# A change to a kernel

A Trainium2 kernel in raw Bass. Each change is traced through the code before it is run; then its result is given, and at the end why.

## The inputs

From the reference program:

~~~python
kernel_name = 'mk_gnn_preln_d2_gnn_r16_4a58ac'
~~~

The reference program's inputs, by name, type and shape:

~~~text
x: float32 [5000, 64]
src: int32 [165000]
dst: int32 [165000]
edge_attr_64: float32 [165000, 64]
edge_weight: float32 [165000]
L0_gnn_encW: float32 [64, 64]
L0_gnn_encb: float32 [64]
L0_gnn_eencW: float32 [64, 64]
L0_gnn_eencb: float32 [64]
L0_gnn_convW1: float32 [4, 64, 128]
L0_gnn_convb1: float32 [4, 128]
L0_gnn_convLnG: float32 [4, 128]
L0_gnn_convLnB: float32 [4, 128]
L0_gnn_convW2: float32 [4, 128, 64]
L0_gnn_convb2: float32 [4, 64]
L0_gnn_t: float32 [4]
L0_gnn_normG: float32 [4, 64]
L0_gnn_normB: float32 [4, 64]
L0_gnn_linW: float32 [64, 64]
L0_gnn_linb: float32 [64]
~~~

## The kernel

This version passes the check below. Parts that the changes do not touch are left out, as marked.

~~~python
from contextlib import ExitStack
import concourse.bass as bass
from concourse import mybir
F32 = mybir.dt.float32
BF16 = mybir.dt.bfloat16
I32 = mybir.dt.int32
ALU = mybir.AluOpType
ACT = mybir.ActivationFunctionType
AX_X = mybir.AxisListType.X
P = 128
N, D, E, L = 5000, 64, 165000, 4
D2 = 2 * D
NT = N // 125
NPAD = P * NT
K = 12
W = P * K
NW = 54
HALF = NW * W
EPAD = 2 * HALF
GT = 4
NG = K // GT
GC = GT * P
B_REAL = E - HALF - (NW - 1) * W
B_PARTS = B_REAL // K
# ... lines 25 to 36 left out
ACCS = 8
# ... lines 38 to 40 left out
class Chain:
    def __init__(self, eng, sem, base=0):
        self.eng, self.sem, self.base, self.n = eng, sem, base, 0
    def __call__(self, ins):
        self.n += 1
        ins.then_inc(self.sem, 1)
        self.eng.wait_ge(self.sem, self.base + self.n)
def gnn(nc, x, src, dst, edge_attr, edge_weight, encW, encb, eencW, eencb, W1, b1, lnG, lnB, W2, b2,
        t, normG, normB, linW, linb, out):
    def dram(name, shape, dt=F32):
        return nc.dram_tensor(name, shape, dt).ap()
    src_flat = dram("src_flat", [EPAD])
    wgt_flat = dram("wgt_flat", [EPAD])
    dst_tab = dram("dst_tab", [TILES + 1, CTILE])
    run_pen = dram("run_pen", [EPAD + 16], BF16)
    cnt_tab = dram("cnt_tab", [NPAD])
# ... lines 57 to 62 stand in the diff
        def sb(name, shape, dt=F32, ctx=whole):
            return ctx.enter_context(nc.sbuf_tensor(name, shape, dt))[tuple([slice(None)] * len(shape))]
        def sem(name):
            return whole.enter_context(nc.semaphore(name))
        ident = sb("ident", [P, P])
        ones = sb("ones", [P, P])
        attrW = sb("attrW", [P, P])
# ... lines 70 to 76 left out
        h_cur = sb("h_cur", [P, NT, D])
# ... lines 78 to 90 left out
        ps = [whole.enter_context(nc.psum_tensor(f"ps{i}", [P, 512], F32))[:, :] for i in range(8)]
        with ExitStack() as c:
# ... lines 93 to 110 left out
            before = sb("before", [P, NT], F32, c)
# ... lines 112 to 127 left out
            cleared, pool_made, id_made = sem("cleared"), sem("pool_made"), sem("id_made")
            in_dst, in_src, in_wgt, in_par, in_x, in_enc, in_bfirst = (
                sem(f"in_{n}") for n in ("dst", "src", "wgt", "par", "x", "enc", "bfirst"))
            in_prev, tdiag_ok, in_cnt, in_cpen = (sem(n) for n in ("in_prev", "tdiag_ok", "in_cnt", "in_cpen"))
            assert TILES == 3 * 512
            out_tabs, out_dst, out_pen, out_cnt = (
                sem(f"out_{n}") for n in ("tabs", "dst", "pen", "cnt"))
            dst_f, src_f, pen_f, tlast_ps, bcnt_ok, bcnt_ps, tiles_ok, cnt_ok = (
                sem(f"has_{n}") for n in ("dstf", "srcf", "penf", "tlastps", "bcnt", "bcntps", "tiles", "cnt"))
            tlast_sb, xnT_ps, xnT_sb, enc_ps, enc_sb = (
                sem(f"has_{n}") for n in ("tlastsb", "xnTps", "xnTsb", "encps", "encsb"))
            g_cleared, norm_v, norm_a, norm_g = (sem(n) for n in ("g_cleared", "norm_v", "norm_a", "norm_g"))
            RG = 2
            in_rows = [sem(f"in_rows{i}") for i in range(RG)]
            set_step = sem("set_step")
            node_ok, signs_ok = sem("node_ok"), sem("signs_ok")
            N_CLEAR = 6
            SIGNED = range(17, NT)
            with nc.Block() as block:
                @block.sync
                def _(sp):
                    real = (P - 1) * FLAT
                    for n, (dest, flat, done, pads, count) in enumerate((
# ... lines 151 to 155 left out
                        if n == 0:
                            sp.wait_ge(g_cleared, 1)
                            sp.dma_start(h_cur[0:N // NT, :, :].rearrange("p t d -> p (t d)"),
                                         x.rearrange("(p t) d -> p (t d)", t=NT)).then_inc(in_x, 16)
# ... lines 160 to 175 left out
                    sp.dma_start(cpen_b[:, :], run_pen[HALF:HALF + 1].unsqueeze(0)).then_inc(in_cpen, 16)
                    for k in range(NC_CHUNK):
                        sp.wait_ge(enc_sb, k + 1)
                        sp.dma_start(h_tab.rearrange("(p t) d -> p t d", t=NT)[:, k * CT:(k + 1) * CT, :],
                                     h_cur[:, k * CT:(k + 1) * CT, :]).then_inc(out_tabs, 16)
                    sp.wait_ge(cnt_ok, 1)
                    sp.dma_start(cnt_tab.rearrange("(p t) -> p t", t=NT), cnt_r[:, :]).then_inc(out_cnt, 16)
                    sp.wait_ge(out_cnt, 16)
# ... lines 184 to 186 left out
                    sp.wait_ge(out_tabs, 16 * (1 + 2 + ACCS + NC_CHUNK))
                @block.gpsimd
                def _(g):
                    g.iota(node_i[:, :], [[1, NT]], 0, NT).then_inc(pool_made, 1)
                    g.iota(win_i[:, :], [[W, NW]], HALF, 0).then_inc(pool_made, 1)
                    g.dma_start(b_first_i[:, :], dst[HALF:HALF + 1].partition_broadcast(P)).then_inc(in_bfirst, 16)
                    g.memset(h_cur[:, :, :], 0.0).then_inc(g_cleared, 1)
# ... lines 194 to 221 left out
                def _(a):
                    a.wait_ge(cleared, N_CLEAR)
                    a.dma_start(attrW[0:D, 0:D], eencW).then_inc(in_par, 16)
                    a.dma_start(attrW[D:D2, D:D2], eencW).then_inc(in_par, 16)
# ... lines 226 to 235 left out
                    for dest, v in ((nGs, normG), (nBs, normB)):
                        a.dma_start(dest[:, 0:L - 1, :].rearrange("p l d -> p (l d)"),
                                    v[1:L, :].rearrange("l d -> (l d)").partition_broadcast(P)).then_inc(in_par, 16)
                        a.dma_start(dest[:, L - 1, :], v[0, :].partition_broadcast(P)).then_inc(in_par, 16)
# ... lines 240 to 254 left out
                    for k in range(NC_CHUNK):
                        for half in range(2):
# ... lines 257 to 259 left out
                            a.activation(xnT[:, half, :], ps[4 + half][0:D, :], ACT.Relu).then_inc(xnT_sb, 1)
                    a.wait_ge(in_par, 16 * 17)
                @block.tensor
                def _(pe):
# ... lines 264 to 288 left out
                    pe.matmul(ps[0][:, 0:1], ones[:, :], b_cnt[:, :], start=True, stop=True).then_inc(bcnt_ps, 1)
                @block.vector
                def _(v):
# ... lines 292 to 304 left out
                    v.tensor_tensor(tdiag[:, :, :], ends.broadcast_to([P, CPART, P]),
                                    ident.unsqueeze(1).broadcast_to([P, CPART, P]), ALU.mult).then_inc(tdiag_ok, 1)
                    for i in range(3):
                        v.wait_ge(tlast_ps, i + 1)
                        v.tensor_copy(tlast_b[:, i * 512:(i + 1) * 512], ps[1 + i][:, :]).then_inc(tlast_sb, 1)
# ... lines 310 to 314 left out
                    for n in range(SIGNED[0]):
                        link(v.tensor_scalar(junk[:, :], tlast_b[:, :], node[:, n:n + 1], None, ALU.is_le, ALU.add,
                                             accum_out=cnt_t[:, n:n + 1]))
                        if n == 0:
                            v.wait_ge(in_x, 16)
# ... lines 320 to 357 left out
                    v.wait_ge(in_cpen, 16)
# ... lines 359 to 377 left out
                    link(v.tensor_scalar(cnt_t[:, :], cnt_t[:, :], float(ZROW), None, ALU.add))
                    link(v.tensor_copy(last_idx[:, :], cnt_t[:, :]))
        with ExitStack() as c:
# ... lines 381 to 386 stand in the diff
            u = [sb(f"u{i}", [P, W], F32, c) for i in range(2)]
            lg = [sb(f"lg{i}", [P, W], F32, c) for i in range(2)]
            runmax = sb("runmax", [P, W], F32, c)
            segmax = sb("segmax", [P, W], F32, c)
            ex = sb("ex", [P, W + 1], F32, c)
            uex = sb("uex", [P, W], F32, c)
            den = [sb(f"den{i}", [P, W], F32, c) for i in range(2)]
            num = [sb(f"num{i}", [P, W], F32, c) for i in range(2)]
            st_all = sb("st_all", [P, 2, 2, K, D2], F32, c)
# ... lines 396 to 423 left out
            xg_in = [[sem(f"xg_in{i}_{gr}") for gr in range(NG)] for i in range(2)]
            ea_in, idx_in, rp_in, st_out = (
                [sem(f"{n}{i}") for i in range(2)] for n in ("ea_in", "idx_in", "rp_in", "st_out"))
            z_ps, u_ok, l_ok, diff_ok, ex_ok, max_ok, sums_ok, back_ps, back_sb = (
                sem(n) for n in ("z_ps", "u_ok", "l_ok", "diff_ok", "ex_ok", "max_ok", "sums_ok", "back_ps", "back_sb"))
            dve_step, node_step, centre_step, den_ok, tcur_ok, gather_go = (
                sem(n) for n in ("dve_step", "node_step", "centre_step", "den_ok", "tcur_ok", "gather_go"))
            carry_ok, prow_ps, pold_in, pdiff_ok, pexp_ok, pnew_ok, patched = (
                sem(n) for n in ("carry_ok", "prow_ps", "pold_in", "pdiff_ok", "pexp_ok", "pnew_ok", "patched"))
            dn_in = [sem(f"dn_in{i}") for i in range(MC)]
            hin_ok, hinT_ps, hinT_sb, y_ps, ysum_ok, yroot_ok, y_ok, yT_ps, zT_sb, o_ps = (
                sem(n) for n in ("hin_ok", "hinT_ps", "hinT_sb", "y_ps", "ysum_ok", "yroot_ok", "y_ok", "yT_ps", "zT_sb",
                                 "o_ps"))
# ... lines 437 to 442 stand in the diff
            with nc.Block() as block:
# ... lines 444 to 457 stand in the diff
                        for h in range(2):
                            sp.dma_start(rp[b][h * D:(h + 1) * D, :], run_pen[bass.ds(h * HALF + w * W, W + 1)]
                                         .partition_broadcast(D)).then_inc(rp_in[b], 16)
                    sums_v = sums[0:EPAD, :].rearrange("(h w p k) c -> h w p (k c)", h=2, w=NW, p=P)
                    def store(g, w, b):
                        sp.wait_ge(back_sb, BU * (g + 1) + BS0)
# ... lines 464 to 494 stand in the diff
                        sp.dma_start(sums[bass.ds(last, 1), :], pnew.rearrange("p a d -> p (a d)")).then_inc(patched, 16)
# ... lines 496 to 506 stand in the diff
                    def window(g, i, l, b):
                        g_.wait_ge(idx_in[b], 32 * (l * PAIRS + i + 1))
                        g_.sem_inc(gather_go, 1)
                        for k in range(K):
                            if k % GT == 0:
                                g_.wait_ge(z_ps, NG * g + k // GT + 1 - NG * 2 + Z0)
                                g_.sem_inc(gather_go, 1)
                            for h in range(2):
                                g_.indirect_dma_start(xg[b][:, k, h, :], None, h_tab[:, :], bass.IndirectOffsetOnAxis(
                                    ap=idx[b][:, h, k:k + 1], axis=0)).then_inc(xg_in[b][k // GT], 16)
                    g_.sem_inc(ha_ok, 1)
                    with g_.Fori(0, L) as l:
                        g_.wait_ge(tab_out, 16 * MC * l + 16)
                        g_.sem_inc(gather_go, 1)
# ... lines 521 to 523 left out
                        g_.wait_ge(patched, 16 * (l + 1))
                        g_.sem_inc(gather_go, 1)
                        for t_ in range(NT):
                            g_.indirect_dma_start(dn[:, t_, :], None, sums[:, :], bass.IndirectOffsetOnAxis(
                                ap=last_idx[:, t_:t_ + 1], axis=0)).then_inc(dn_in[t_ // MT], 16)
                        for k in range(MC):
                            cs = slice(k * MT, (k + 1) * MT)
                            g_.wait_ge(hn_ok, MC * l + k + 1)
                            g_.sem_inc(gather_go, 1)
                            g_.tensor_tensor(h_cur[:, cs, :], h_cur[:, cs, :],
                                             ncur[:, 0:1, :].broadcast_to([P, MT, D]), ALU.mult
                                             ).then_inc(gain_ok, 1)
                            g_.wait_ge(gain_ok, MC * l + k + 1)
                            g_.sem_inc(gather_go, 1)
                            g_.tensor_tensor(h_cur[:, cs, :], h_cur[:, cs, :],
                                             ncur[:, 1:2, :].broadcast_to([P, MT, D]), ALU.add
                                             ).then_inc(ha_ok, 1)
                @block.tensor
# ... lines 542 to 549 stand in the diff
                                for h in range(2):
                                    ins = pe.matmul(ps[6 + (NG * b + gr) % 2][h * D:(h + 1) * D, j * P:(j + 1) * P],
                                                    ea[b][:, h, gr * GT + j, :], ident[:, :], start=True, stop=True)
                            ins.then_inc(at_ps, 1)
# ... lines 554 to 560 stand in the diff
                                                xg[b][:, gr * GT + j, :, :].rearrange("p h d -> p (h d)"), ident[:, :],
                                                start=False, stop=True, skip_group_check=True)
                            ins.then_inc(z_ps, 1)
                    def back(g, b):
                        for r in range(BU):
                            gr, s_ = r % NG, r // NG
                            if r == 0:
                                pe.wait_ge(den_ok, g + 1)
                            if r == NG:
                                pe.wait_ge(sums_ok, g + 1 + S0)
                            pe.wait_ge(back_sb, BU * g + r + 1 - 3 + BS0)
                            sum_v = (den, num)[s_][b].rearrange("c (p k) -> c k p", k=K)
                            for j in range(GT):
# ... lines 574 to 588 stand in the diff
                        pe.wait_ge(back_sb, BU * (g0 + NW) + BS0)
                        for j in range(4):
                            ins = pe.matmul(ps[3][0:1, j * P:(j + 1) * P], carry[:, j:j + 1], ident[:, :],
                                            start=True, stop=True)
                        ins.then_inc(prow_ps, 1)
                        pe.wait_ge(u_ok, NG * (g0 + NW) + U0)
                        base = MC * l
                        for k in range(MC + 1):
                            if k < MC:
                                pe.wait_ge(hin_ok, base + k + 1)
                                for j in range(MT):
                                    dest = ps[0][0:D, j * P:(j + 1) * P]
                                    pe.matmul(dest, h_cur[:, k * MT + j, :], ident[:, :], start=True, stop=False)
                                    ins = pe.matmul(dest, hin[:, j, :], ident[:, :], start=False, stop=True)
                                ins.then_inc(hinT_ps, 1)
                            if k:
                                pe.wait_ge(y_ok, base + k)
                                for j in range(MT):
                                    ins = pe.transpose(ps[3][:, j * P:(j + 1) * P], y[:, j, :], ident[:, :])
                                ins.then_inc(yT_ps, 1)
                            if k < MC:
                                pe.wait_ge(hinT_sb, base + k + 1)
                                for j in range(MT):
                                    ins = pe.matmul(ps[6 + k % 2][:, j * P:(j + 1) * P],
                                                    hinT[:, j * P:(j + 1) * P], W1c[:, :], start=True, stop=True)
                                ins.then_inc(y_ps, 1)
                            if k:
                                pe.wait_ge(zT_sb, base + k)
                                if k > 1:
                                    pe.wait_ge(x_ok, base + k - 1)
                                for j in range(MT):
# ... lines 620 to 625 stand in the diff
                    a.sem_inc(at_sb, A0)
                    a.sem_inc(l_ok, L0)
# ... lines 628 to 638 stand in the diff
                        for gr in range(NG):
                            a.wait_ge(z_ps, NG * g + gr + 1 + Z0)
                            a.activation(u[b].rearrange("c (p k) -> c k p", k=K)[:, gr * GT:(gr + 1) * GT, :],
                                         ps[gr].rearrange("c (k p) -> c k p", p=P), ACT.Relu, bias=attrB[:, 0:1]
                                         ).then_inc(u_ok, 1)
                        a.wait_ge(u_ok, NG * (g + 1) + U0)
                        a.activation(lg[b][:, :], u[b][:, :], ACT.Identity, bias=tcur[:, 1:2], scale=tcur[:, 0:1]
                                     ).then_inc(l_ok, 1)
                    def empty(g, i, l, b):
                        a.wait_ge(st_out[b], 32 * (l * PAIRS + i) + 32)
                        for r in range(BU):
                            gr, s_ = r % NG, r // NG
                            a.wait_ge(back_ps, BU * g + r + 1 + BP0)
                            a.activation(st[b].rearrange("p h k c -> p k h c")[:, gr * GT:(gr + 1) * GT, :,
                                                                               s_ * D:(s_ + 1) * D],
                                         ps[3 + r % 3].rearrange("p (k h c) -> p k h c", k=GT, h=2), ACT.Copy
                                         ).then_inc(back_sb, 1)
# ... lines 656 to 674 stand in the diff
                        a.wait_ge(pdiff_ok, l + 1)
                        a.activation(pdiff[:, :, :], pdiff[:, :, :], ACT.Exp, scale=-1.0).then_inc(pexp_ok, 1)
                        base = MC * l
                        for k in range(MC + 3):
                            if k < MC:
                                a.wait_ge(hinT_ps, base + k + 1)
                                a.activation(hinT[0:D, :], ps[0][0:D, :], ACT.Copy).then_inc(hinT_sb, 1)
                            if 0 < k <= MC:
# ... lines 683 to 685 left out
                                a.activation(zT[:, :], ps[3][:, :], ACT.Relu, scale=lncur[:, 0:1], bias=lncur[:, 1:2]
# ... lines 687 to 703 left out
                                a.activation(xroot[:, k % 2, :], xroot[:, k % 2, :], ACT.Sqrt, scale=1.0 / D, bias=ln_eps[:, 0:1]
                                             ).then_inc(xroot_ok, 1)
                            if k > 2:
# ... lines 707 to 712 stand in the diff
                    v.sem_inc(sums_ok, S0)
                    STEPS = 6
                    def window(g, w, i, l, b):
                        link = Chain(v, dve_step, g * STEPS)
                        v.wait_ge(l_ok, g + 1 + L0)
                        link(v.tensor_tensor_scan(runmax[:, :], rp[b][:, 0:W], lg[b][:, :], carry[:, 0:1],
                                                  ALU.min, ALU.max))
                        v.tensor_tensor_scan(segmax[:, ::-1], rp[b][:, 1:W + 1][:, ::-1], runmax[:, ::-1], -BIG,
# ... lines 721 to 723 left out
                        v.tensor_copy(wmax[:, bass.ds(w, 1)], segmax[:, 0:1])
                        v.tensor_tensor(ex[:, 1:W + 1], segmax[:, :], lg[b][:, :], ALU.subtract).then_inc(diff_ok, 1)
# ... lines 726 to 750 left out
                    with v.Fori(0, L) as l:
# ... lines 752 to 764 left out
                        v.tensor_scalar(tcur[:, 1:2], tcur[:, 0:1], EPS, None, ALU.mult).then_inc(tcur_ok, 1)
# ... lines 766 to 813 left out
        with ExitStack() as c:
            TW = 2 * K
            TB = 8
# ... lines 817 to 827 left out
            flat = sb("flat", [P, K, 2], F32, c)
# ... lines 829 to 832 left out
            tri = sb("tri", [P, P], F32, c)
            djunk = sb("djunk", [P, P], F32, c)
            trash_i = sb("trash_i", [P, 1], I32, c)
            trash = sb("trash", [P, 1], F32, c)
            hT = sb("hT", [D, 2, MT * P], F32, c)
            squares = sb("squares", [P, MT, D], BF16, c)
            froot = sb("froot", [P, 2, MT], F32, c)
            fmean = sb("fmean", [P, MT], F32, c)
# ... lines 841 to 856 stand in the diff
            ROUNDS = TW // ACCS
            PAIRS = NW // 2
            with nc.Block() as block:
                @block.sync
                def _(sp):
                    split = sp.value_load(patch_i[0:1, 1:2], min_val=0, max_val=N - 1)
                    heads = run_head[0:EPAD, :].rearrange("(h w p k) d -> h w p (k d)", h=2, w=NW, p=P)
                    def load_heads(w, b):
                        sp.wait_ge(hdT_ps, NG * w - NG + HP0)
                        for h in range(2):
                            sp.dma_start(hd[b][:, h, :, :].rearrange("p k d -> p (k d)"), heads[h, w]).then_inc(hd_in[b], 16)
                    def load_lists(w, b):
                        sp.wait_ge(scan_ok, w + 1)
                        for h in range(2):
                            sp.dma_start(rp[b][h * D:(h + 1) * D, :], run_pen[bass.ds(h * HALF + w * W, W)]
                                         .partition_broadcast(D)).then_inc(run_in[b], 16)
                        sp.wait_ge(tgt_ok, w + 1)
                        sp.sem_inc(load_go, 1)
                        for h in range(2):
                            piece = bass.ds(h * HALF + w * W, W)
                            for dest, lst in ((sf, src_flat), (wl, wgt_flat)):
                                sp.dma_start(dest[b][:, h, :], lst[piece].rearrange("(p k) -> p k", k=K)).then_inc(ls_in[b], 16)
                            sp.dma_start(srcB[b][:, h, :], src_flat[bass.ds(h * HALF + w * W, W)]
# ... lines 880 to 895 stand in the diff
                    with sp.Fori(1, PAIRS) as i:
                        for b in range(2):
                            load_heads(2 * i + b, b)
# ... lines 899 to 905 left out
                    sp.wait_ge(tab_sum, ACCS)
                    sp.dma_start(out.rearrange("(p t) d -> p (t d)", t=NT),
                                 xin[0:N // NT, :, :].rearrange("p t d -> p (t d)")).then_inc(out_ok, 16)
                    sp.wait_ge(out_ok, 16)
                @block.gpsimd
                def _(g_):
                    g_.sem_inc(landed, 1)
                    g_.iota(trash_i[:, :], [[1, 1]], TRASH, 1).then_inc(ftrash, 1)
                    g_.wait_ge(fclr, 2)
                    g_.affine_select(out=tri[:, :], in_=tri[:, :], compare_op=ALU.is_gt, fill=0.0, base=0,
                                     pattern=[[-1, P]], channel_multiplier=1).then_inc(ftri, 1)
                    for t_ in range(NT):
                        if t_ % MT == 0:
                            g_.wait_ge(fh_ok, t_ // MT + 1)
                        g_.indirect_dma_start(run_head[:, :], bass.IndirectOffsetOnAxis(
# ... lines 921 to 934 stand in the diff
                                ap=tgt[b][:, t_:t_ + 1], axis=0), vm[b][:, t_, :], None,
                                compute_op=ALU.add).then_inc(added[i], 16)
                    scatter(0, 0, first=True)
                    with g_.Fori(1, PAIRS) as i:
# ... lines 939 to 942 left out
                def _(pe):
                    pe.sem_inc(merged_ps, MP0)
                    pe.sem_inc(hdT_ps, HP0)
                    pe.sem_inc(gh_ps, GP0)
                    for k in range(MC):
                        s_ = k % 2
                        if k > 1:
                            pe.wait_ge(fT_sb, k - 1)
                        for j in range(MT):
                            ins = pe.transpose(ps[s_][0:D, j * P:(j + 1) * P], h_cur[:, k * MT + j, :], ident[:, :])
                        ins.then_inc(fT_ps, 1)
                        pe.wait_ge(fT_sb, k + 1)
                        if k > 1:
                            pe.wait_ge(fo_ok, k - 1)
# ... lines 957 to 959 left out
                        ins.then_inc(fo_ps, 1)
                    pe.wait_ge(fo_ok, MC)
                    def forward(w, i, b):
                        pe.wait_ge(hd_in[b], 32 * (i + 1))
                        for gr in range(NG):
                            pe.wait_ge(hdT_sb, NG * w + gr + 1 - NG + HS0)
                            for j in range(GT):
                                for h in range(2):
                                    ins = pe.matmul(ps[HBANK[gr]][h * D:(h + 1) * D, j * P:(j + 1) * P],
                                                    hd[b][:, h, gr * GT + j, :], ident[:, :], start=True, stop=True)
                            ins.then_inc(hdT_ps, 1)
                    def merge(w, b):
                        pe.wait_ge(scan_ok, w + 1 + SC0)
                        for gr in range(NG):
                            pe.wait_ge(gh_sb, NG * w + gr + 1 - NG + GS0)
# ... lines 975 to 979 left out
                        for q in range(NB):
                            slot = (NB * b + q) % 2
                            pe.wait_ge(gh_sb, NG * w + q + 1 + GS0)
                            pe.wait_ge(eq_ok, NB * w + q + 1)
                            pe.wait_ge(v_sb, NB * w + q + 1 - 2 + V0)
                            for j in range(TB):
                                t_ = q * TB + j
                                ins = pe.matmul(ps[MBANK[slot]][:, j * D:(j + 1) * D], eqw[:, q, j, :],
                                                gh[b][:, t_ // 2, t_ % 2, :], start=True, stop=True)
                            ins.then_inc(merged_ps, 1)
# ... lines 990 to 999 left out
                def _(a):
                    a.sem_inc(v_sb, V0)
                    a.sem_inc(hdT_sb, HS0)
                    a.sem_inc(gh_sb, GS0)
                    for k in range(MC + 1):
                        if k < MC:
                            a.wait_ge(fT_ps, k + 1)
                            if k > 1:
                                a.wait_ge(fo_ps, k - 1)
                            a.activation(hT[:, k % 2, :], ps[k % 2][0:D, :], ACT.Copy).then_inc(fT_sb, 1)
# ... lines 1010 to 1018 left out
                    def heads(w, i, b):
# ... lines 1020 to 1022 left out
                        for gr in range(NG):
                            a.wait_ge(hdT_ps, NG * w + gr + 1 + HP0)
                            a.activation(hdT[b].rearrange("c (p k) -> c k p", k=K)[:, gr * GT:(gr + 1) * GT, :],
                                         ps[HBANK[gr]].rearrange("c (k p) -> c k p", p=P), ACT.Copy).then_inc(hdT_sb, 1)
                    def rows(w, b):
                        a.wait_ge(merged_ps, NB * (w - 1) + MP0)
                        for gr in range(NG):
                            a.wait_ge(gh_ps, NG * w + gr + 1 + GP0)
                            a.activation(gh[b].rearrange("p k h d -> p (k h d)")[:, gr * 512:(gr + 1) * 512],
                                         ps[GBANK[gr]][:, :], ACT.Copy).then_inc(gh_sb, 1)
                        a.wait_ge(landed, w + 1)
                        for q in range(NB):
                            a.wait_ge(merged_ps, NB * w + q + 1 + MP0)
                            a.activation(vm[b].rearrange("p t d -> p (t d)")[:, q * 512:(q + 1) * 512],
                                         ps[MBANK[(NB * b + q) % 2]][:, :], ACT.Copy).then_inc(v_sb, 1)
                    heads(0, 0, 0)
                    with a.Fori(0, PAIRS - 1) as i:
# ... lines 1040 to 1043 left out
                    heads(NW - 1, PAIRS - 1, 1)
                    rows(NW - 2, 0)
                    rows(NW - 1, 1)
                @block.vector
                def _(v):
                    v.sem_inc(tgt_ok, T0)
# ... lines 1050 to 1060 stand in the diff
                    for k in range(MC + 1):
                        if k:
                            v.wait_ge(fc_ok, k)
                        if k < MC:
                            cs = slice(k * MT, (k + 1) * MT)
                            v.wait_ge(fo_ps, k + 1)
                            v.tensor_tensor(xin[:, cs, :], xin[:, cs, :],
                                            ps[2 + k % 2][:, 0:MT * D].rearrange("p (t d) -> p t d", d=D), ALU.add
                                            ).then_inc(fo_ok, 1)
                            v.wait_ge(fo_ok, k + 1)
                            link(v.tensor_reduce(fmean[:, :], xin[:, cs, :], AX_X, ALU.add))
                            link(v.tensor_scalar(fmean[:, :], fmean[:, :], 1.0 / D, None, ALU.mult))
                            v.tensor_tensor(h_cur[:, cs, :], xin[:, cs, :], fmean.unsqueeze(2).broadcast_to([P, MT, D]),
                                            ALU.subtract).then_inc(fc_ok, 1)
                        if k:
# ... lines 1076 to 1080 left out
                            v.tensor_scalar(h_cur[:, cs, :], h_cur[:, cs, :], 0.0, None, ALU.max).then_inc(fh_ok, 1)
                    v.wait_ge(ftri, 1)
                    MS = TW + 4
                    def spread(w, b):
                        v.wait_ge(hdT_sb, NG * (w + 1) + HS0)
                        v.wait_ge(gh_ps, NG * (w - 1) + GP0)
# ... lines 1087 to 1089 left out
                    def targets(w, i, b):
                        link = Chain(v, m_step, w * MS)
                        v.wait_ge(ls_in[b], 96 * (i + 1))
                        for t_ in range(TW):
                            k, h = t_ // 2, t_ % 2
                            q = t_ // TB
                            if t_ % TB == 0:
                                v.wait_ge(merged_ps, NB * (w - 1) + q + 1 + MP0)
                            row = srcB[b][:, h, :].rearrange("p (e k) -> p k e", k=K)[:, k, :]
                            ins = v.tensor_scalar(eqw[:, q, t_ % TB, :], row, sf[b][:, h, k:k + 1],
                                                  wl[b][:, h, k:k + 1], ALU.is_equal, ALU.mult)
                            if t_ % TB == TB - 1:
                                ins.then_inc(eq_ok, 1)
                            link(v.scalar_tensor_tensor(out=djunk[:, :], in0=row, scalar=sf[b][:, h, k:k + 1], in1=tri[:, :],
                                                        op0=ALU.is_equal, op1=ALU.mult, accum_out=dup[:, t_:t_ + 1]))
                        v.wait_ge(landed, w + 1)
                        srcs = flat.rearrange("p k h -> p (k h)")
                        v.tensor_copy(flat[:, :, :], sf[b].rearrange("p h k -> p k h"))
                        link(v.tensor_scalar(dup[:, :], dup[:, :], 1.0, None, ALU.min))
                        link(v.tensor_scalar(move[:, :], srcs, -1.0, trash[:, 0:1], ALU.mult, ALU.add))
                        link(v.tensor_tensor(move[:, :], move[:, :], dup[:, :], ALU.mult))
# ... lines 1111 to 1117 stand in the diff
                    with v.Fori(1, PAIRS) as i:
                        spread(2 * i, 0)
                        targets(2 * i, i, 0)
                        spread(2 * i + 1, 1)
                        targets(2 * i + 1, i, 1)
                    for i in range(ACCS):
                        v.wait_ge(tab_in[i % 2], 16 * (i // 2 + 1))
                        v.tensor_tensor(xin[:, :, :], xin[:, :, :], tabs[i % 2][:, :, :], ALU.add).then_inc(tab_sum, 1)
# ... lines 1126 to 1148 left out
~~~

## The check

Each version is built for the chip and then run in the instruction-level simulator with its race detector on. The run must end, and the outputs must be finite and agree with the reference within bounds. A version can fail by a data race, a semaphore race, a deadlock, NaN or inf, wrong values, a read of memory that it has not written, or a refusal by the build. The simulator fills memory that was never written with NaN and refuses most reads of bytes that still belong to an earlier tile.

## Change 1, to the kernel above

~~~diff
--- before.py
+++ after.py
@@ -57,6 +57,7 @@
     h_tab = dram("h_tab", [NPAD, D])
     sums = dram("sums", [EPAD + P, D2])
     run_head = dram("run_head", [EPAD + NPAD, D])
+    enc_tab = dram("enc_tab", [NW, P, W])
     acc = [dram(f"acc{i}", [NPAD + P, D]) for i in range(ACCS)]
     ZROW = EPAD
     with ExitStack() as whole:
@@ -381,6 +382,7 @@
             xg = [sb(f"xg{i}", [P, K, 2, D], F32, c) for i in range(2)]
             ea = [sb(f"ea{i}", [P, 2, K, D], F32, c) for i in range(2)]
             at = sb("at", [P, NG, GC], F32, c)
+            enc = [sb(f"enc{i}", [P, NG, GC], F32, c) for i in range(2)]
             idx = [sb(f"idx{i}", [P, 2, K], I32, c) for i in range(2)]
             rp = [sb(f"rp{i}", [P, W + 1], BF16, c) for i in range(2)]
             keep = [sb(f"keep{i}", [P, W], BF16, c) for i in range(2)]
@@ -437,6 +439,8 @@
             x_ok, xsum_ok, xroot_ok, hn_ok, ha_ok, gain_ok, h_ok, tab_out = (
                 sem(n) for n in ("x_ok", "xsum_ok", "xroot_ok", "hn_ok", "ha_ok", "gain_ok", "h_ok", "tab_out"))
             at_ps, at_sb, heads_zero, load_go = sem("at_ps"), sem("at_sb"), sem("heads_zero"), sem("load_go")
+            code_ps, code_sb = sem("code_ps"), sem("code_sb")
+            code_in, code_out = ([sem(f"{n}{i}") for i in range(2)] for n in ("code_in", "code_out"))
             BU = 2 * NG
             Z0, U0, L0, M0, S0, BP0, BS0, A0 = 2 * NG, NG, 2, 2, 2, 2 * BU, 3, 2
             PAIRS = NW // 2
@@ -444,14 +448,19 @@
                 @block.sync
                 def _(sp):
                     last = sp.value_load(patch_i[0:1, 0:1], min_val=HALF, max_val=EPAD - 1)
-                    def load(g, w, b, parts=P):
+                    def load(g, w, b, parts=P, first=False):
                         sp.wait_ge(z_ps, NG * g + NG - NG * 2 + Z0)
                         for h in range(2):
                             n = parts if h else P
                             piece = bass.ds(h * HALF + w * W, n * K)
                             sp.dma_start(idx[b][0:n, h, :], src[piece].rearrange("(p k) -> p k", k=K)).then_inc(idx_in[b], 16)
-                            sp.dma_start(ea[b][0:n, h, :, :], edge_attr[piece, :].rearrange("(p k) f -> p k f", k=K)
-                                         ).then_inc(ea_in[b], 16)
+                            if first:
+                                sp.dma_start(ea[b][0:n, h, :, :], edge_attr[piece, :].rearrange("(p k) f -> p k f", k=K)
+                                             ).then_inc(ea_in[b], 16)
+                        if not first:
+                            sp.dma_start(enc[b].rearrange("c g e -> c (g e)"),
+                                         enc_tab[bass.ds(w, 1), :, :].rearrange("o c e -> (o c) e")
+                                         ).then_inc(code_in[b], 16)
                         sp.wait_ge(max_ok, g + 1)
                         sp.wait_ge(l_ok, g + 1)
                         sp.sem_inc(load_go, 1)
@@ -464,31 +473,41 @@
                         for h in range(2):
                             sp.dma_start(sums_v[h, w], st[b][:, h, :, :].rearrange("p k c -> p (k c)")
                                          ).then_inc(st_out[b], 16)
+                    def store_codes(g, w, b):
+                        sp.wait_ge(code_sb, NG * (g + 1))
+                        sp.dma_start(enc_tab[bass.ds(w, 1), :, :].rearrange("o c e -> (o c) e"),
+                                     enc[b].rearrange("c g e -> c (g e)")).then_inc(code_out[b], 16)
                     head_pieces = run_head[0:EPAD, :].rearrange("(g p i) d -> g p (i d)", g=L * NW, p=P)
                     def clear(g):
                         sp.dma_start(head_pieces[g], zeros[:, :]).then_inc(heads_zero, 16)
                     def store_nodes(k):
                         sp.dma_start(h_tab.rearrange("(p t) d -> p t d", t=NT)[:, k * MT:(k + 1) * MT, :],
                                      h_cur[:, k * MT:(k + 1) * MT, :]).then_inc(tab_out, 16)
-                    sp.sem_inc(tab_out, 16)
-                    load(0, 0, 0)
-                    load(1, 1, 1)
-                    with sp.Fori(0, L) as l:
+                    def layer(l, first):
                         with sp.Fori(0, PAIRS - 2) as i:
                             for b in range(2):
-                                load(l * NW + 2 * i + 2 + b, 2 * i + 2 + b, b)
+                                load(l * NW + 2 * i + 2 + b, 2 * i + 2 + b, b, P, first)
+                                if first:
+                                    store_codes(2 * i + b, 2 * i + b, b)
                                 store(l * NW + 2 * i + b, 2 * i + b, b)
                                 clear(l * NW + 2 * i + b)
                         for b in range(2):
-                            load(l * NW + NW - 2 + b, NW - 2 + b, b, B_PARTS if b else P)
+                            load(l * NW + NW - 2 + b, NW - 2 + b, b, B_PARTS if b else P, first)
+                            if first:
+                                store_codes(NW - 4 + b, NW - 4 + b, b)
                             store(l * NW + NW - 4 + b, NW - 4 + b, b)
                             clear(l * NW + NW - 4 + b)
                         for b in range(2):
+                            if first:
+                                store_codes(NW - 2 + b, NW - 2 + b, b)
                             store(l * NW + NW - 2 + b, NW - 2 + b, b)
                             clear(l * NW + NW - 2 + b)
                         for b in range(2):
                             sp.wait_ge(st_out[b], 32 * PAIRS * (l + 1) + 32)
                         sp.dma_start(pold.rearrange("p a d -> p (a d)"), sums[bass.ds(last, 1), :]).then_inc(pold_in, 16)
+                        if first:
+                            for b in range(2):
+                                sp.wait_ge(code_out[b], 16 * PAIRS + 16)
                         for b in range(2):
                             load((l + 1) * NW + b, b, b)
                         sp.wait_ge(pnew_ok, l + 1)
@@ -496,11 +515,18 @@
                         for k in range(MC):
                             sp.wait_ge(h_ok, MC * l + k + 1)
                             store_nodes(k)
+                    sp.sem_inc(tab_out, 16)
+                    load(0, 0, 0, P, True)
+                    load(1, 1, 1, P, True)
+                    layer(0, True)
+                    with sp.Fori(1, L) as l:
+                        layer(l, False)
                     sp.wait_ge(tab_out, 16 * MC * L + 16)
                     sp.wait_ge(heads_zero, 16 * L * NW)
                     for b in range(2):
                         sp.wait_ge(idx_in[b], 32 * (PAIRS * L + 1))
-                        sp.wait_ge(ea_in[b], 32 * (PAIRS * L + 1))
+                        sp.wait_ge(ea_in[b], 32 * PAIRS)
+                        sp.wait_ge(code_in[b], 16 * (PAIRS * (L - 1) + 1))
                         sp.wait_ge(rp_in[b], 32 * (PAIRS * L + 1))
                 @block.gpsimd
                 def _(g_):
@@ -542,8 +568,8 @@
                 def _(pe):
                     pe.sem_inc(z_ps, Z0)
                     pe.sem_inc(back_ps, BP0)
-                    def forward(g, i, l, b):
-                        pe.wait_ge(ea_in[b], 32 * (l * PAIRS + i + 1))
+                    def encode(g, i, b):
+                        pe.wait_ge(ea_in[b], 32 * (i + 1))
                         for gr in range(NG):
                             pe.wait_ge(at_sb, NG * g + gr + 1 - 2 + A0)
                             for j in range(GT):
@@ -554,7 +580,21 @@
                         for gr in range(NG):
                             pe.wait_ge(u_ok, NG * g + gr + 1 - NG + U0)
                             pe.wait_ge(at_sb, NG * g + gr + 1 + A0)
-                            pe.matmul(ps[gr][:, :], attrW[:, :], at[:, gr, :], start=True, stop=True)
+                            pe.matmul(ps[gr][:, :], attrW[:, :], at[:, gr, :], start=True, stop=True
+                                      ).then_inc(code_ps, 1)
+                    def recall(g, i, l, b):
+                        pe.wait_ge(code_in[b], 16 * ((l - 1) * PAIRS + i + 1))
+                        for gr in range(NG):
+                            pe.wait_ge(u_ok, NG * g + gr + 1 - NG + U0)
+                            pe.matmul(ps[gr][:, :], ident[:, :], enc[b][:, gr, :], start=True, stop=True)
+                    def forward(g, i, l, b, first):
+                        if first:
+                            encode(g, i, b)
+                        else:
+                            recall(g, i, l, b)
+                        for gr in range(NG):
+                            if first:
+                                pe.wait_ge(code_sb, NG * g + gr + 1)
                             pe.wait_ge(xg_in[b][gr], 32 * GT * (l * PAIRS + i + 1))
                             for j in range(GT):
                                 ins = pe.matmul(ps[gr][:, j * P:(j + 1) * P],
@@ -574,15 +614,16 @@
                                 ins = pe.transpose(ps[3 + r % 3][:, j * P:(j + 1) * P], sum_v[:, gr * GT + j, :],
                                                    ident[:, :])
                             ins.then_inc(back_ps, 1)
-                    with pe.Fori(0, L) as l:
+                    def layer(l, first):
                         g0 = l * NW
-                        forward(g0, 0, l, 0)
+                        pe.wait_ge(tcur_ok, l + 1)
+                        forward(g0, 0, l, 0, first)
                         with pe.Fori(0, PAIRS - 1) as i:
-                            forward(g0 + 2 * i + 1, i, l, 1)
+                            forward(g0 + 2 * i + 1, i, l, 1, first)
                             back(g0 + 2 * i, 0)
-                            forward(g0 + 2 * i + 2, i + 1, l, 0)
+                            forward(g0 + 2 * i + 2, i + 1, l, 0, first)
                             back(g0 + 2 * i + 1, 1)
-                        forward(g0 + NW - 1, PAIRS - 1, l, 1)
+                        forward(g0 + NW - 1, PAIRS - 1, l, 1, first)
                         back(g0 + NW - 2, 0)
                         back(g0 + NW - 1, 1)
                         pe.wait_ge(carry_ok, l + 1)
@@ -620,6 +661,9 @@
                                     ins = pe.matmul(ps[2][:, j * D:(j + 1) * D], zT[:, j * P:(j + 1) * P], W2c[:, :],
                                                     start=True, stop=True)
                                 ins.then_inc(o_ps, 1)
+                    layer(0, True)
+                    with pe.Fori(1, L) as l:
+                        layer(l, False)
                 @block.scalar
                 def _(a):
                     a.sem_inc(u_ok, U0)
@@ -628,11 +672,19 @@
                     a.sem_inc(back_sb, BS0)
                     for b in range(2):
                         a.sem_inc(st_out[b], 32)
-                    def logits(g, i, l, b):
+                        a.sem_inc(code_out[b], 16)
+                    def codes(g, i, b):
                         for gr in range(NG):
                             a.wait_ge(z_ps, NG * (g - 1) + gr + 1 + Z0)
                             a.wait_ge(at_ps, NG * g + gr + 1)
                             a.activation(at[:, gr, :], ps[6 + (NG * b + gr) % 2][:, :], ACT.Copy).then_inc(at_sb, 1)
+                        a.wait_ge(code_out[b], 16 * i + 16)
+                        for gr in range(NG):
+                            a.wait_ge(code_ps, NG * g + gr + 1)
+                            a.activation(enc[b][:, gr, :], ps[gr][:, :], ACT.Copy).then_inc(code_sb, 1)
+                    def logits(g, i, l, b, first):
+                        if first:
+                            codes(g, i, b)
                         a.wait_ge(sums_ok, g + 1 - 2 + S0)
                         a.wait_ge(rp_in[b], 32 * (l * PAIRS + i + 1))
                         a.activation(keep[b][:, :], rp[b][:, 0:W], ACT.Relu, scale=1.0 / BIG)
@@ -656,19 +708,19 @@
                     def exponentials(g):
                         a.wait_ge(diff_ok, g + 1)
                         a.activation(ex[:, :], ex[:, :], ACT.Exp, scale=-1.0).then_inc(ex_ok, 1)
-                    with a.Fori(0, L) as l:
+                    def layer(l, first):
                         g0 = l * NW
                         a.wait_ge(tcur_ok, l + 1)
-                        logits(g0, 0, l, 0)
+                        logits(g0, 0, l, 0, first)
                         exponentials(g0)
                         with a.Fori(0, PAIRS - 1) as i:
-                            logits(g0 + 2 * i + 1, i, l, 1)
+                            logits(g0 + 2 * i + 1, i, l, 1, first)
                             empty(g0 + 2 * i, i, l, 0)
                             exponentials(g0 + 2 * i + 1)
-                            logits(g0 + 2 * i + 2, i + 1, l, 0)
+                            logits(g0 + 2 * i + 2, i + 1, l, 0, first)
                             empty(g0 + 2 * i + 1, i, l, 1)
                             exponentials(g0 + 2 * i + 2)
-                        logits(g0 + NW - 1, PAIRS - 1, l, 1)
+                        logits(g0 + NW - 1, PAIRS - 1, l, 1, first)
                         empty(g0 + NW - 2, PAIRS - 1, l, 0)
                         exponentials(g0 + NW - 1)
                         empty(g0 + NW - 1, PAIRS - 1, l, 1)
@@ -707,6 +759,9 @@
                                 cs = slice((k - 3) * MT, (k - 2) * MT)
                                 a.wait_ge(ha_ok, base + k - 2 + 1)
                                 a.activation(h_cur[:, cs, :], h_cur[:, cs, :], ACT.Relu).then_inc(h_ok, 1)
+                    layer(0, True)
+                    with a.Fori(1, L) as l:
+                        layer(l, False)
                 @block.vector
                 def _(v):
                     v.sem_inc(max_ok, M0)
@@ -841,16 +896,15 @@
             finv = sb("finv", [P, MT], F32, c)
             xin = sb("xin", [P, NT, D], F32, c)
             tabs = [x_acc, h_cur]
-            fx_in, fclr, ftri, ftrash, fT_ps, fT_sb, fo_ps, fo_ok, f_step, fh_ok, h2_out, hb_in = (
-                sem(f"f_{n}") for n in ("xin", "clr", "tri", "trash", "Tps", "Tsb", "ops", "ook", "step", "hok", "h2out",
-                                        "hbin"))
+            fclr, ftri, ftrash, fT_ps, fT_sb, fo_ps, fo_ok, fh_ok = (
+                sem(f"f_{n}") for n in ("clr", "tri", "trash", "Tps", "Tsb", "ops", "ook", "hok"))
             lin_ok, fc_ok, fsum_ok, froot_ok = (sem(f"f_{n}") for n in ("lin", "centred", "sum", "root"))
             hd_in, ls_in, run_in = ([sem(f"{n}{i}") for i in range(2)] for n in ("hd_in", "ls_in", "run_in"))
             added = [sem(f"added{i}") for i in range(ACCS)]
             heads_out, hdT_ps, hdT_sb, scan_ok, gh_ps, gh_sb = (
                 sem(n) for n in ("heads_out", "hdT_ps", "hdT_sb", "scan_ok", "gh_ps", "gh_sb"))
-            eq_ok, merged_ps, v_sb, tgt_ok, m_step, scat_go, landed = (
-                sem(n) for n in ("eq_ok", "merged_ps", "v_sb", "tgt_ok", "m_step", "scat_go", "landed"))
+            eq_ok, merged_ps, v_sb, tgt_ok, m_step, landed = (
+                sem(n) for n in ("eq_ok", "merged_ps", "v_sb", "tgt_ok", "m_step", "landed"))
             tab_in, tab_sum, out_ok = [sem("tab_in0"), sem("tab_in1")], sem("tab_sum"), sem("out_ok")
             MP0, V0, T0, HP0, HS0, SC0, GP0, GS0 = 2 * NB, 2, 2, 2 * NG, NG, 2, 2 * NG, NG
             HBANK, GBANK, MBANK = (0, 1, 2), (3, 6, 7), (4, 5)
@@ -880,16 +934,16 @@
                                          .partition_broadcast(P)).then_inc(ls_in[b], 16)
                     sp.wait_ge(fclr, 1)
                     sp.dma_start(xin[0:N // NT, :, :].rearrange("p t d -> p (t d)"),
-                                 x.rearrange("(p t) d -> p (t d)", t=NT)).then_inc(fx_in, 16)
+                                 x.rearrange("(p t) d -> p (t d)", t=NT)).then_inc(in_x, 16)
                     for b in range(2):
                         load_lists(b, b)
                     sp.wait_ge(fh_ok, MC)
                     sp.dma_start(h_tab.rearrange("(p t) d -> p (t d)", t=NT),
-                                 h_cur.rearrange("p t d -> p (t d)")).then_inc(h2_out, 16)
-                    sp.wait_ge(h2_out, 16)
+                                 h_cur.rearrange("p t d -> p (t d)")).then_inc(out_cnt, 16)
+                    sp.wait_ge(out_cnt, 32)
                     with nc.allow_non_contiguous_dma("one row, as a column"):
                         sp.dma_start(hs[1][D:D2, W - 1:W], h_tab[bass.ds(split, 1), :].rearrange("a d -> d a")
-                                     ).then_inc(hb_in, 16)
+                                     ).then_inc(in_cpen, 16)
                     sp.wait_ge(heads_out, 16 * NT)
                     load_heads(0, 0)
                     load_heads(1, 1)
@@ -921,14 +975,14 @@
                             ap=first_idx[:, t_:t_ + 1], axis=0), h_cur[:, t_, :], None).then_inc(heads_out, 16)
                     def scatter(w, b, first=False):
                         g_.wait_ge(v_sb, NB * (w + 1) + V0)
-                        g_.sem_inc(scat_go, 1)
+                        g_.sem_inc(gather_go, 1)
                         g_.wait_ge(tgt_ok, w + 1 + T0)
-                        g_.sem_inc(scat_go, 1)
+                        g_.sem_inc(gather_go, 1)
                         for t_ in range(TW):
                             i, r = t_ % ACCS, t_ // ACCS
                             if not first or r:
                                 g_.wait_ge(added[i], 16 * (ROUNDS * w + r))
-                                g_.sem_inc(landed if t_ == ACCS - 1 else scat_go, 1)
+                                g_.sem_inc(landed if t_ == ACCS - 1 else gather_go, 1)
                             elif t_ == ACCS - 1:
                                 g_.sem_inc(landed, 1)
                             g_.indirect_dma_start(acc[i][:, :], bass.IndirectOffsetOnAxis(
@@ -1050,11 +1104,11 @@
                     v.sem_inc(scan_ok, SC0)
                     v.memset(xin[:, :, :], 0.0).then_inc(fclr, 1)
                     v.memset(tri[:, :], 1.0).then_inc(fclr, 1)
-                    link = Chain(v, f_step)
+                    link = Chain(v, centre_step, 9)
                     link(v.memset(hs[1][0:D, W - 1:W], 0.0))
                     v.wait_ge(ftrash, 1)
                     link(v.tensor_copy(trash[:, :], trash_i[:, :]))
-                    v.wait_ge(fx_in, 16)
+                    v.wait_ge(in_x, 32)
                     v.tensor_tensor(xin[:, :, :], xin[:, :, :], linbs.unsqueeze(1).broadcast_to([P, NT, D]), ALU.add
                                     ).then_inc(lin_ok, 1)
                     v.wait_ge(lin_ok, 1)
@@ -1111,7 +1165,7 @@
                         link(v.tensor_tensor(move[:, :], move[:, :], srcs, ALU.add))
                         v.tensor_copy(tgt[b][:, :], move[:, :]).then_inc(tgt_ok, 1)
                     targets(0, 0, 0)
-                    v.wait_ge(hb_in, 16)
+                    v.wait_ge(in_cpen, 32)
                     spread(0, 0)
                     spread(1, 1)
                     targets(1, 0, 1)
~~~

### Trace

1. Hunks in order.
 - New DRAM `enc_tab [NW,P,W]`.
 - New SBUF `enc0`, `enc1`, `[P,NG,GC]` F32.
 - New semaphores `code_ps`, `code_sb`, `code_in[2]`, `code_out[2]`.
 - Sync: `load` gains `first`, `store_codes` is added, the layer body becomes `layer(0, True)` plus `Fori(1, L)`, and the end waits change.
 - Tensor: `forward` splits into `encode` and `recall`, touching `ps[0..2]`. A `tcur_ok` wait is added.
 - Scalar: `codes` copies `ps[gr]` to `enc`.
 - Stage three: five semaphores are replaced by `in_x`, `out_cnt`, `in_cpen`, `centre_step` and `gather_go`.

2. Space. NG = 3 and GC = 512, so each `enc` takes 6144 bytes and the pair takes 12288 bytes per partition. Printed neighbours are large: thirteen buffers of about 6144 bytes, `st_all` at 24576, `xg` and `ea` at 12288 each. The declarations in lines 396 to 423 are left out, so no total can be formed. It may be tight and stays open. For semaphores, six are added and five removed, and all live in `whole`, so the net is one more. The total is likewise hidden in part.

3. Shapes. `enc_tab[bass.ds(w, 1), :, :]` is [1,128,1536] and becomes [128,1536]. `enc[b].rearrange("c g e -> c (g e)")` is [128,1536]. They match. W = 128*12 = 1536 = NG*GC.

4. Does every window get stored once? The loop `Fori(0, PAIRS - 2)` has i = 0..24 and stores windows 0..49. Then `NW - 4 + b` gives 50 and 51, and `NW - 2 + b` gives 52 and 53. That is 27 per b. `code_out[b]` starts at 16 from Scalar and ends at 16+432 = 448, equal to `16 * PAIRS + 16`. This wait stands before `load((l + 1) * NW + b, b, b)`, so no DMA reads `enc_tab` or overwrites `enc[b]` before the stores land. The DMA rule that a queue does not order completion is met by these full counts.

5. Can Scalar overwrite `enc[b]` under its store? `codes` waits `code_out[b], 16 * i + 16`. At i=0 the value 16 is there at once. At i=1 (window 2) it needs 32, the store of window 0. At i=26 it needs 432, which is 26 stores. At most one store per b is in flight, since `store_codes` waits `code_sb, NG * (g + 1)`, which Scalar reaches only after its own wait. No mixing of increments results.

6. Does that wait close a cycle? For window 2, Scalar needs `store_codes(0)`.
 - Sync reaches it after `load(2)`, which waits `z_ps` ≥ 3*2-3+6 = 9, meaning window 0 is finished by Tensor. It also waits `max_ok` ≥ 3 and `l_ok` ≥ 3, both window 0.
 - Tensor on window 0 needs `code_sb` 1..3, from `codes(0)`, which waits nothing later.
 - A middle window g needs `store_codes(g-2)`. Before it Sync runs `store(g-3)`, needing `empty(g-3)`, which Scalar issues before `logits(g-1)`. `load(g)` needs only window g-2 results.
 - At the end, window 53 needs the store of 51, issued after `load(53)`, which depends on window 51.
 No cycle.

7. PSUM in layer 0. Tensor writes `ps[gr]` with `start=True` and increments `code_ps`. Scalar waits `NG * g + gr + 1`, copies, and increments `code_sb`. Tensor waits the same count before the accumulating matmuls with `start=False`. While Scalar reads bank 0, Tensor may write bank 1 or 2, which are different banks. A Scalar read does not alter the written bits, so the later matmul accumulates as intended. `u_ok` guards the overwrite: `code_sb` alone would not, but `NG * g + gr + 1 - NG + U0` = 3g+gr+1 is reached when window g-1's Relu of bank gr is done.

8. `recall` from g=54. The wait `code_in[b], 16 * ((l - 1) * PAIRS + i + 1)` gives 16 for l=1,i=0, 432 for l=1,i=26, and 448 for l=2,i=0. Loads per b: one at the end of layer 0, then 27 in each of layers 1 to 3, since each of them loads 26 within and one ahead. The total is 82, and the end wait is `PAIRS * (L - 1) + 1` = 82. `ea_in` gets 27 pairs, matching `32 * PAIRS`. `idx_in` is still 109 pairs.

9. Who protects `enc[b]` from the next load? `z_ps` for window g-2 is incremented by a matmul issued after the `recall` matmuls, and matmuls complete in program order. Thus the load of window g waits past every read.

10. Removed waits in layers 1..3: `at_sb` used to hold Tensor behind Scalar at a layer start. Does anything now write `ps[0..2]` early? Scalar's read of `ps[0]` for `hinT` is closed by Tensor's `hinT_sb` wait. The last output in `ps[2]` is awaited by `x_ok, base + k - 1` only for the previous chunk, so the last chunk has no such wait. The new `pe.wait_ge(tcur_ok, l + 1)` covers it: Vector increments it in layer l's preamble, behind its earlier reads and their dependent chain. Banks 6 and 7 are read for `y`, closed by `y_ok`; `recall` does not write them. Banks 3..5 keep `back_sb`, and `yT` in bank 3 is closed by `zT_sb`.

11. Could that `tcur_ok` wait hang? Vector sets it ahead of its windows. Scalar already waited on it at the same place, and Tensor's layer l-1 work is issued in full. Lines 752 to 764 are left out, but Scalar's identical wait gates the old path as well.

12. Last window. Layer 0 fills only `B_PARTS` partitions of `ea[1]` for half 1; the rest keep window 51's finite data, whose encoding is stored. Later layers reload all 1536 columns, with `idx` still holding its old rows. The values match recomputation. An identity as the stationary operand returns `enc` unchanged, with `attrB` still added in the Relu.

13. Python-level zero. `l * NW + 2 * i + 2 + b` with l=0 is an int plus a loop value, and `h * HALF + w * W` already has that form. `head_pieces[g]` takes ints or values. No new operand form appears.

14. Reused semaphores. `in_x` had 16 and now 32, with the wait at 32. `out_cnt` goes 16 then 32, wait 32. `in_cpen` goes 16 then 32, wait 32. Each first count was awaited in stage one. `gather_go` replaces `scat_go`; the printed code shows only increments for either. `Chain(v, centre_step, 9)` needs exactly 9 increments before stage three. Those lines are left out, so this constant cannot be confirmed.

15. Weighing. The riskiest new access is the DMA load of `enc_tab` into `enc[b]` at the layer 0/1 boundary, closed by `sp.wait_ge(code_out[b], 16 * PAIRS + 16)`. The next is the early write of `ps[2]`, closed by the `tcur_ok` wait. No printed line leads to a fault. What remains is unseen: the SBUF total, the semaphore total and the constant 9. The forecast is a pass, with a build refusal for space as the main alternative.

Verdict before the run: it passes the check (chance of passing: 76 in 100).

### Result

The version passed the check. It also gave the right result on a Trainium2 chip.

## Why change 1 passed

A near version failed with a data race:

~~~text
PsumBankConflict: PSUM bank conflict (core 0): DVE READ(ps2) and the earlier PE WRITE(ps2) both use PSUM bank 2, partitions 0-31, and nothing orders them: the earlier instruction is PE instruction #3693 and engine DVE is only synchronized with PE instructions through #3690.
Prior Instruction I-2393 :  PE Matmult wait:S[u_ok]>=R[PE_tmp_2390] out=[dt.float32@ps2_set:[[512, 128], [1, 512]]] in=[dt.float32@enc0_set+1024:[[1536, 128], [1, 512]], dt.float32@ident_set:[[128, 128], [1, 128]]] start_tensor_calc=True stop_tensor_calc=True tile_size=(128, 128) tile_position=(0, 0) 
[cut]
~~~

From that version to this one:

~~~diff
--- before.py
+++ after.py
@@ -617,4 +617,5 @@
                     def layer(l, first):
                         g0 = l * NW
+                        pe.wait_ge(tcur_ok, l + 1)
                         forward(g0, 0, l, 0, first)
                         with pe.Fori(0, PAIRS - 1) as i:
~~~

The easiest place to break is the layer boundary. Tensor's last output matmuls write `ps[2]`, and Vector reads them. The chunk loop waits `x_ok, base + k - 1`, so nothing there covers the last chunk.

In the next layer `recall` writes `ps[2]` from `enc[b]`. Its `u_ok` wait asks for 3g+3 in bank 2, a count already reached at `pe.wait_ge(u_ok, NG * (g0 + NW) + U0)`. Its `code_in` wait concerns a load issued before `pnew_ok`. Neither involves Vector's read.

The near version lacked only `pe.wait_ge(tcur_ok, l + 1)`. Its message names exactly this pair: a matmul with `enc0_set+1024` and `ident_set` into `ps2`, waiting on `u_ok`, against a DVE read of `ps2`. With the line, Tensor starts a layer only after Vector's increment on writing `tcur`, which stands after the previous layer's reads in Vector's order. The statements just before it are left out.

The earlier kernel needed no such line: its bank write waited on `at_sb`, which Scalar raised after its own `a.wait_ge(tcur_ok, l + 1)`. Layers 1 to 3 no longer use `at_sb`.

The deciding rule, from the message and the Trainium skill's PSUM page, is that two engines must be ordered on one bank and quadrant; on the chip a collision is a hardware error.

The trace in hindsight. The forecast was right. Step 10 decided it: it asked what the removed `at_sb` waits had held back, found the last chunk's `ps[2]` uncovered, and closed it with the `tcur_ok` wait. Step 15 placed that access second, behind the `enc_tab` load; the near version's run shows it is a real hazard. Steps 2, 11 and 14 leaned on left-out lines. The result settles that the SBUF and semaphore totals fit, that the `tcur_ok` wait does not hang, and that `Chain(v, centre_step, 9)` passes.

To carry over. When a change drops a producer stage from later loop trips, list the waits that went with it and find what each held back transitively; here Scalar's `at_sb` carried Vector's release of `ps[2]` across the layer boundary.
